# A change to a kernel

A Trainium2 kernel in raw Bass. Each change is traced through the code before it is run; then its result is given, and at the end why.

## The inputs

From the reference program:

~~~python
kernel_name = 'mk_recurrent_d1_jaxref_r4_8a5df0'
~~~

The reference program's inputs, by name, type and shape:

~~~text
L0_attn_hidden_states: float32 [8, 512, 512]
L0_attn_Wqkv_w: float32 [4096, 512]
L0_attn_Wqkv_b: float32 [4096]
L0_attn_lambda_q1: float32 [128]
L0_attn_lambda_k1: float32 [128]
L0_attn_lambda_q2: float32 [128]
L0_attn_lambda_k2: float32 [128]
L0_attn_subln_w: float32 [256]
L0_attn_out_w: float32 [512, 2048]
L0_attn_out_b: float32 [512]
L0_ffn_weight: float32 [512, 512]
L0_ffn_bias: float32 [512]
~~~

## The kernel

This version passes the check below. Parts that the changes do not touch are left out, as marked.

~~~python
import math
from collections import namedtuple
from contextlib import ExitStack
import concourse.bass as bass
from concourse import mybir
F32 = mybir.dt.float32
F16 = mybir.dt.float16
BF16 = mybir.dt.bfloat16
I32 = mybir.dt.int32
ALU = mybir.AluOpType
ACT = mybir.ActivationFunctionType
AX = mybir.AxisListType
MAX_REDUCE = bass.bass_isa.ReduceOp.max
P = 128
B, S, HID = 8, 512, 512
NT = S // P
NC = HID // P
G = 4
CH = 4096
D = 128
E = 2 * D
QC, KC, VC = 0, 16, 24
OC = 16
STEPS = 8
NS = G * STEPS
LAYER = 1
LAMBDA_INIT = 0.8 - 0.6 * math.exp(-0.3 * LAYER)
EPS = 1e-5
HID_ROOT = math.sqrt(HID) * 1.001
EXP_MASK = 0x7F800000
X_SCALE = 16.0
ON_SCALE = 2.0 ** 11
# ... lines 33 to 81 stand in the diff
    n = hi = v = ffn = 0
    rows = []
    for b in range(-1, B):
        steps = schedule(b > 0, b < B - 1) if b >= 0 else [PROLOGUE]
        for step in steps:
            row = []
            for kind, g, j in step:
                gate = 4 * b + j
# ... lines 90 to 97 left out
FIRST, PLAN, FILLS = plan()
assert len(FIRST) % 2 == 0
END = [Fill("out", 0, k, FILLS + k - (NT - 2), 0, 0, 0, 0, (B - 1) * NT + k) for k in (NT - 2, NT - 1)]
NSTEPS = B * NS
def place(n):
    return n // NS, n % NS // STEPS, n % STEPS, (n % STEPS // 2 + 1) * P
def fill_of(kind, b, g, j):
    rows = [FIRST, *PLAN]
    lo = max(0, b * NS + 1 - (NS // 4 if g == 0 and kind in ("q", "k", "v", "xT") else 0) - (2 if kind == "xT" else 0))
    for row in rows[lo:lo + NS + NS // 4]:
        for f in row:
            if (f.kind, f.g, f.j) == (kind, g, j):
                return f.n
    raise KeyError((kind, b, g, j))
# ... lines 112 to 124 left out
def build(nc, x_d, wqkv_d, bqkv_d, lq1_d, lk1_d, lq2_d, lk2_d, sub_d, ow_d, ob_d, fw_d, fb_d, out_d):
    x_v = x_d.rearrange("b (k p) h -> b p k h", p=P)
    out_v = out_d.rearrange("b (k p) h -> b p k h", p=P)
    ctx = ExitStack()
    with ctx:
        def sb(name, shape, dt):
            return ctx.enter_context(nc.sbuf_tensor(name, shape, dt))
        def sem(name):
            return ctx.enter_context(nc.semaphore(name))
# ... lines 134 to 136 left out
        xT = sb("xT", [P, 2, NC, S], F16)
# ... lines 138 to 140 left out
        qkv16 = qkv[:].bitcast(F16).rearrange("p (u n) -> p u n", u=2)
        qT = [qkv16[:, u, 0:4096].rearrange("p (s c t) -> p s c t", s=2, c=4) for u in range(2)]
        kT = [qkv16[:, u, 4096:6144].rearrange("p (s c t) -> p s c t", s=2, c=2) for u in range(2)]
        vv = [qkv16[:, u, 6144:8192].rearrange("p (s k e) -> p s k e", s=2, k=NT) for u in range(2)]
        xin = sb("xin", [P, NT, HID], F32)
        aq = sb("aq", [P, NT, HID], BF16)
# ... lines 147 to 160 stand in the diff
        vbias = sb("vbias", [P, G, E], F32)
        obias = sb("obias", [P, HID], F32)
        fbias = sb("fbias", [P, HID], F32)
# ... lines 164 to 170 stand in the diff
        scl = sb("scl", [P, G, 8], F32)
        bsc = sb("bsc", [P, G, 8], F32)
        ssc = sb("ssc", [P, 16], F32)
        small = sb("small", [P, 64], F32)
        neglam, sigma, cout = small[:, 0:1], small[:, 1:2], small[:, 2:3]
        eg = small[:, 4:8]
        subs = small[:, 8:10]
        minushalf = small[:, 10:11]
        eps = small[:, 11:12]
        apart = small[:, 40:41]
# ... lines 181 to 195 stand in the diff
        am = sb("am", [P, 3, 16], F32)
        ps = ctx.enter_context(nc.psum_tensor("ps", [P, 8, 512], F32))
        fbank = [ps[:, 0, :], ps[:, 1, :]]
        sc_ps = [ps[:, 2:4, :], ps[:, 4:6, :]]
        o_ps = [ps[:, 6, 0:E], ps[:, 7, 0:E]]
# ... lines 201 to 205 left out
        ld_fw = sem("ld_fw")
        ld_x = sem("ld_x")
        ld_res = sem("ld_res")
        res_free = sem("res_free")
        consts = sem("consts")
# ... lines 211 to 219 left out
        su_hi = sem("su_hi")
        su_free = sem("su_free")
# ... lines 222 to 234 stand in the diff
        var_done = sem("var_done")
        norm_done = sem("norm_done")
        on_hi = sem("on_hi")
        on_lo = sem("on_lo")
        oT_done = [sem(f"oT_done{h}") for h in range(2)]
        fill_done = sem("fill_done")
# ... lines 241 to 243 left out
        v_lo = sem("v_lo")
        tanh_done = sem("tanh_done")
        tanh_one = sem("tanh_one")
        gate_done = sem("gate_done")
        gated = sem("gated")
        summed = sem("summed")
        stat1 = sem("stat1")
        stat2 = sem("stat2")
# ... lines 252 to 254 left out
        xn_done = sem("xn_done")
        q_link = sem("q_link")
        step_done = sem("step_done")
        q_added = sem("q_added")
        round_done = sem("round_done")
        q_done = sem("q_done")
        block = ctx.enter_context(nc.Block())
        def wait(eng, s, value):
            if isinstance(value, int) and value <= 0:
                return
            eng.wait_ge(s, value)
        def slot(kind, n):
            t = n if kind == "w" else n + 4
            base = qkv if t < 8 else heads
# ... lines 269 to 281 left out
        def _(sp):
# ... lines 283 to 289 left out
            for n, v in enumerate((lq1_d, lk1_d, lq2_d, lk2_d)):
                sp.dma_start(lam4[:, n * D:(n + 1) * D], v.partition_broadcast(P)).then_inc(ld_lam, 16)
# ... lines 292 to 295 left out
            sp.dma_start(obias[:], ob_d.partition_broadcast(P)).then_inc(ld_bias, 16)
            sp.dma_start(fbias[:], fb_d.partition_broadcast(P)).then_inc(ld_bias, 16)
            for n in range(4, 16):
                load_w(n)
            sp.dma_start(gate[:], fw_d.rearrange("(k p) h -> p k h", p=P)).then_inc(ld_fw, 16)
            for n in range(8):
                sp.wait_ge(su_sq, n // 4 + 2)
                sp.wait_ge(su_pe, 2 * (n + 5))
                nb, half = n // 2, n % 2
                sp.dma_start(slot("o", n), ow_d[nb * P:(nb + 1) * P, half * 1024:(half + 1) * 1024]
                             .rearrange("p (a n) -> p a n", a=2)).then_inc(ld_ow[n], 16)
# ... lines 307 to 315 stand in the diff
                wait(sp, on_lo, n + 1)
                if b and g == 0:
                    sp.wait_ge(fill_done, fill_of("out", b, 0, i) + 1)
                c = 4 * g + 2 * h
                sp.dma_start_transpose(oT[:, c:c + 2, :, i * P:(i + 1) * P].rearrange("p c s t -> p (c s) t"),
                                       on[:, h].rearrange("p c s t -> p (c s t)")).then_inc(oT_done[h], 16)
            def residual(b, k):
                sp.dma_start(xres[:], x_v[b, :, k, :]).then_inc(ld_res, 16)
# ... lines 324 to 339 stand in the diff
                        residual(b - 1, (s - 1) // 2)
                if b == B - 1 and s == LAST_STEP:
                    residual(b, 0)
# ... lines 343 to 352 stand in the diff
                    residual(B - 1, k)
                store(B - 1, k)
            sp.wait_ge(res_free, 16 + 16 * B * NT)
        @block.tensor
        def _(pe):
            mm, tr = nc.tensor.matmul, nc.tensor.transpose
            def split3(out, pairs, start=True, stop=True):
                n = len(pairs)
                for j, ((ah, al), (bh, bl)) in enumerate(pairs):
                    mm(out, ah, bh, start=start and j == 0, stop=False)
                    mm(out, ah, bl, start=False, stop=False)
                    last = mm(out, al, bh, start=False, stop=stop and j == n - 1)
                return last
            def fill(f):
                kind, g, j = f.kind, f.g, f.j
                wait(pe, fill_free, f.n - 1)
# ... lines 369 to 385 left out
                elif kind in ("aT", "wT"):
                    src = aq[:, j, :] if kind == "aT" else gate[:, j, :].bitcast(BF16)
# ... lines 388 to 392 left out
                else:
# ... lines 394 to 396 left out
                    first, end = LAST_PIECES[j][g] if kind == "last" else (0, OC)
# ... lines 398 to 402 left out
                    if end == OC:
                        for h in range(2):
                            pe.wait_ge(oT_done[h], 16 * (heads_in + (G - 1) * NT))
                        last = split3(bank, pairs[OC - 4:], start=False)
                last.then_inc(fill_done, 1)
            def scores(n):
                b, g, r, w = place(n)
# ... lines 410 to 416 stand in the diff
                    out = sc_ps[n % 2][:, m, 0:w]
                    qh, ql = q[:, 0, 2 * h + m, tok], q[:, 1, 2 * h + m, tok]
                    mm(out, qh, k[:, 0, m, 0:w], start=True, stop=False)
                    mm(out, qh, k[:, 1, m, 0:w], start=False, stop=False)
                    last = mm(out, ql, k[:, 0, m, 0:w], start=False, stop=True)
# ... lines 422 to 436 stand in the diff
            for kind, n in setup_order():
                if kind == "fill":
                    if n < NT:
                        pe.wait_ge(xn_done, n + 1)
                    elif n == NT:
# ... lines 442 to 445 left out
                if kind == "scores":
                    pe.wait_ge(fill_free, len(PROLOGUE) - 4)
                    scores(0)
                    continue
# ... lines 450 to 456 stand in the diff
                wait(pe, su_free, m - (SETUP_BANKS - 1))
                for c in range(4):
                    last = tr(setup_bank(m)[:, c * P:(c + 1) * P], slot(kind, n // 2)[:, n % 2, c * P:(c + 1) * P], ident[:])
# ... lines 460 to 474 stand in the diff
                        pe.wait_ge(fill_free, fill_of("aT", b, 0, f.j) + 1)
                    fill(f)
                attend(n)
            for f in END:
                fill(f)
        @block.scalar
        def _(act):
            run = nc.scalar.activation
            act.wait_ge(su_req, 1)
            run(lamv[:, 2:4], lamv[:, 0:2], ACT.Exp).then_inc(su_exp, 1)
# ... lines 485 to 499 left out
            def o_square(t):
                act.wait_ge(ld_ow[t], 16)
                nb, c0 = t // 2, t % 2 * 8
                ins = run(wout[:, 0, c0:c0 + 8, nb * P:(nb + 1) * P],
                          slot("o", t).rearrange("p a (c n) -> p (a c) n", n=P), ACT.Square,
                          accum_out=oamax[:, t:t + 1])
# ... lines 506 to 516 left out
            def fill(f):
                kind, g, j, n = f.kind, f.g, f.j, f.n
                bank = fbank[n % 2]
                if kind in ("q", "k"):
                    act.wait_ge(fill_done, n + 1)
                    run(dst(kind, g, j, 0), bank, ACT.Identity, bias=bsc[:, g, scol(kind, g, j):scol(kind, g, j) + 1])\
                        .then_inc(fill_hi, 1)
                elif kind == "xT":
                    act.wait_ge(fill_done, n + 1)
                    run(xT[:, 0, :, j * P:(j + 1) * P], bank.rearrange("p (a n) -> p a n", a=NC),
                        ACT.Copy, scale=X_SCALE).then_inc(fill_hi, 1)
                elif kind == "v":
                    act.wait_ge(fill_free, n + 1)
                    run(vv[g % 2][:, 0, 2 * j:2 * j + 2, :], v32[:], ACT.Copy).then_inc(v_hi, 1)
                elif kind == "ffn":
                    act.wait_ge(fill_free, n + 1)
                    wait(act, gate_done, f.gate)
                    wait(act, v_lo, f.v)
# ... lines 535 to 553 stand in the diff
                    .then_inc(sq_done, 1)
            def normalised(n):
                h = n % 2
# ... lines 557 to 563 stand in the diff
                if kind == "fill":
                    fill(FIRST[n])
                elif kind == "w":
                    if n >= WB - 8:
                        o_square(n - (WB - 8))
                    elif n % 8 < 4:
                        for a in range(2):
                            square(n // 8 * 8 + 8 + 2 * (n % 8) + a)
                    w_high(n)
# ... lines 573 to 591 stand in the diff
            normalised(NSTEPS - 1)
        @block.vector
        def _(dve):
            ts, tt, stt = nc.vector.tensor_scalar, nc.vector.tensor_tensor, nc.vector.scalar_tensor_tensor
# ... lines 596 to 600 left out
            def power_scale(out, value, power, done=None):
                link(ts(value, value, 2.0 ** -30, None, ALU.max))
                link(ts(value.bitcast(I32), value.bitcast(I32), EXP_MASK, None, ALU.bitwise_and))
                last = ts(out.bitcast(I32), value.bitcast(I32), -1.0, float((254 + power) << 23), ALU.mult, ALU.add)
                if done is not None:
# ... lines 606 to 619 stand in the diff
                elif op == 2:
                    wait(dve, q_link, base + 2)
                    ts(bits[:, 1, :], bits[:, 0, :], EXP_MASK, None, ALU.bitwise_and).then_inc(q_link, 1)
                    wait(dve, q_link, base + 3)
# ... lines 624 to 638 stand in the diff
            for c0, c1, col in ((KC, 8, 0), (QC, 16, 2), (VC, 8, 6)):
                last = nc.vector.tensor_copy(bgrp[:, :, col:col + c1 // G],
                                             bT[:, c0:c0 + c1].rearrange("p (g c) -> p g c", g=G))
            link(last)
            link(stt(out=babs, in0=bgrp, scalar=-1.0, in1=bgrp, op0=ALU.mult, op1=ALU.max))
# ... lines 644 to 695 left out
            nc.vector.tensor_reduce(out=lamv[:, 0:2], in_=lam2[:, 0:2 * D].rearrange("p (m d) -> p m d", m=2),
                                    axis=AX.X, op=ALU.add).then_inc(su_req, 1)
            def lambdas():
                dve.wait_ge(su_exp, 1)
                link(tt(lamv[:, 4:5], lamv[:, 2:3], lamv[:, 3:4], ALU.subtract))
                link(ts(lamv[:, 5:6], lamv[:, 4:5], LAMBDA_INIT, None, ALU.add))
                link(ts(neglam, lamv[:, 5:6], -1.0, None, ALU.mult))
# ... lines 703 to 724 stand in the diff
                if kind in ("q", "k"):
                    dve.wait_ge(fill_hi, f.hi + 1)
                    c = scol(kind, g, j)
                    stt(out=dst(kind, g, j, 1), in0=bank, scalar=bsc[:, g, c:c + 1], in1=dst(kind, g, j, 0),
                        op0=ALU.add, op1=ALU.subtract).then_inc(fill_free, 1)
                elif kind == "xT":
                    dve.wait_ge(fill_hi, f.hi + 1)
                    tok = slice(j * P, (j + 1) * P)
                    stt(out=xT[:, 1, :, tok], in0=bank.rearrange("p (a n) -> p a n", a=NC), scalar=X_SCALE,
                        in1=xT[:, 0, :, tok], op0=ALU.mult, op1=ALU.subtract).then_inc(fill_free, 1)
                elif kind == "v":
                    dve.wait_ge(fill_done, n + 1)
                    wait(dve, v_lo, f.v)
                    wait(dve, gate_done, f.ffn)
                    tt(v32[:], bank.rearrange("p (a e) -> p a e", a=2),
                       vbias[:, g, :].unsqueeze(1).broadcast_to([P, 2, E]), ALU.add).then_inc(fill_free, 1)
                elif kind == "aT":
                    dve.wait_ge(fill_done, n + 1)
                    nc.vector.tensor_copy(aqT[:].rearrange("p a n -> p (a n)"), bank.bitcast(BF16)[:, 0:HID])\
                        .then_inc(fill_free, 1)
                elif kind == "wT":
                    dve.wait_ge(fill_done, n + 1)
                    nc.vector.tensor_copy(wffn[:, :, j * P:(j + 1) * P],
                                          bank.bitcast(BF16)[:, 0:HID].rearrange("p (a n) -> p a n", a=NC))\
                        .then_inc(fill_free, 1)
                elif kind == "ffn":
                    dve.wait_ge(fill_done, n + 1)
                    wait(dve, gated, f.gate - NT + 1)
                    tt(gate[:, j, :], bank, fbias[:], ALU.add).then_inc(fill_free, 1)
                elif kind == "last" and LAST_PIECES[j][g][1] < OC:
                    dve.wait_ge(fill_done, n + 1)
                    nc.vector.memset(apart, 0.0).then_inc(fill_free, 1)
                else:
                    dve.wait_ge(fill_done, n + 1)
                    dve.wait_ge(res_free, 16 * (f.out + 1))
                    stt(out=res[:], in0=bank, scalar=cout, in1=obias[:], op0=ALU.mult, op1=ALU.add)\
                        .then_inc(fill_free, 1)
            def maxima(n, m):
                b, g, r, w = place(n)
                u = n % 2
                dve.wait_ge(scores_done, n + 1)
                c = 4 * g + 2 * (r % 2) + m
                sc = sc_ps[u][:, m, 0:w]
                nc.vector.tensor_tensor_reduce(sc, sc, mask[:, S - w:S], ssc[:, c:c + 1], BIG, ALU.add, ALU.min,
# ... lines 769 to 797 stand in the diff
                ts(xin[:, k, :], xin[:, k, :], mv[:, 0:1], rstd[:, 1:2], ALU.subtract, ALU.mult).then_inc(xn_done, 1)
            dve.wait_ge(ld_bias, 48)
            dve.wait_ge(res_free, 16)
            for kind, n in setup_order():
                if kind == "fill":
                    fill(FIRST[n])
                    if n == len(PROLOGUE) - 2:
                        o_bound()
                elif kind == "scores":
# ... lines 807 to 853 stand in the diff
        @block.gpsimd
        def _(pool):
            pt = nc.gpsimd.tensor_tensor
            for m in (ident, identb, mask):
                nc.gpsimd.memset(m[:], 0.0).then_inc(consts, 1)
            pool.wait_ge(consts, 3)
            for m in (ident, identb):
                nc.gpsimd.affine_select(out=m[:], in_=m[:], compare_op=ALU.not_equal, fill=1.0, base=0,
# ... lines 862 to 876 stand in the diff
                wait(pool, veps, n + 1)
                pt(rstd[:, 1:2], rstd[:, 0:1], minushalf, ALU.pow).then_inc(rstd_done, 1)
            def normalise(k, n):
                pt(xin[:, k, :], xin[:, k, :], mv[:, 0:1].broadcast_to([P, HID]), ALU.subtract).then_inc(centred, 1)
                wait(pool, rstd_done, n + 1)
                wait(pool, centred, n - (NT - 1))
                pt(xin[:, k, :], xin[:, k, :], rstd[:, 1:2].broadcast_to([P, HID]), ALU.mult).then_inc(xn_done, 1)
# ... lines 884 to 888 left out
            def bounds(g):
# ... lines 890 to 893 left out
                link(pt(b, b, root_hid.broadcast_to([P, 8]), ALU.mult))
                link(pt(b, b, babs[:, g, :], ALU.add))
                nc.gpsimd.partition_all_reduce(amax[:, g, :], b, P, MAX_REDUCE).then_inc(su_red, 1)
            for k in range(NT):
                root(k)
# ... lines 899 to 906 stand in the diff
                   ALU.subtract).then_inc(v_lo, 1)
            v_low(0, 0, 0)
            pool.wait_ge(su_req, 2)
            link(pt(otmp[:, 0:1], otmp[:, 0:1], half, ALU.pow))
            nc.gpsimd.partition_all_reduce(otmp[:, 2:4], otmp[:, 0:2], P, MAX_REDUCE).then_inc(su_red, 1)
            v_low(0, 1, 1)
            def gating(f):
                pool.wait_ge(tanh_done, f.gate + 1)
                pt(t2, t2, one.broadcast_to([P, HID]), ALU.add).then_inc(tanh_one, 1)
                pool.wait_ge(tanh_one, f.gate + 1)
                pt(gate[:, f.j, :], t2, gate[:, f.j, :], ALU.mult).then_inc(gate_done, 1)
            def finish(f):
                pool.wait_ge(fill_free, f.n + 1)
                pt(res[:], res[:], gate[:, f.j, :], ALU.mult).then_inc(gated, 1)
                pool.wait_ge(gated, f.out + 1)
                pool.wait_ge(ld_res, (f.out + 1) * 16)
# ... lines 923 to 943 stand in the diff
                    norm_of(n - 1)
                    for f in PLAN[n - 1]:
                        if f.kind == "ffn":
# ... lines 947 to 966 stand in the diff
                    finish(f)
_INS = ["L0_attn_hidden_states", "L0_attn_Wqkv_w", "L0_attn_Wqkv_b", "L0_attn_lambda_q1", "L0_attn_lambda_k1",
# ... lines 969 to 985 left out
~~~

## The check

Each version is built for the chip and then run in the instruction-level simulator with its race detector on. The run must end, and the outputs must be finite and agree with the reference within bounds. A version can fail by a data race, a semaphore race, a deadlock, NaN or inf, wrong values, a read of memory that it has not written, or a refusal by the build. The simulator fills memory that was never written with NaN and refuses most reads of bytes that still belong to an earlier tile. The race detector takes semaphore waits and drains, with what follows from them, as order. Queue order serves between TensorE's matmuls and transposes, except in the row-tile case below; on another engine it does not order a compute instruction's write after an earlier compute instruction's read, whatever the distance. It also counts as data races, when nothing orders them, two engines on one PSUM bank and 32-partition quadrant, reads included; two matmuls from different row tiles of one tiling mode into one bank and quadrant; and two Pool instructions in which different Q7 cores both read or both write the same 16 partitions, the cores being counted from each operand's start partition. A wait on an engine's compute instruction covers its earlier compute instructions. Most reads of SBUF or PSUM bytes last written under another tensor's name are refused, padding included.

## Change 1, to the kernel above

~~~diff
--- before.py
+++ after.py
@@ -33,49 +33,48 @@
 SQ_SCALE = 2.0 ** -4 / ON_SCALE
 MASKED = -2.0 ** 126
 BIG = 2.0 ** 127
+AHEAD = 2
+PH = 4 - AHEAD
 ROUND = (22 << 23) + (1 << 22)
 QUANT = 6
 QLINKS = 5
-PREP = 2 + QUANT
-NORM_STEPS = [9, 12, 15, 18]
-QUANT_STEPS = [12, 17, 23, 27]
-PREP_AT = [(0, 0), (0, 1)] + [(0, 1), (1, 1), (2, 1), (2, 2), (3, 2), (4, 2)]
-ROUND_AT = 3
+QUANT_AT = {(s, slot): [(k + a, op) for a, op in ops] for s, k in ((1, 0), (3, 2)) for slot, ops in (
+    ("maxima", [(0, 0), (0, 1), (0, 2), (0, 3)]),
+    ("projected", [(0, 4), (0, 5), (1, 0), (1, 1), (1, 2), (1, 3)]),
+    ("end", [(1, 4), (1, 5)]))}
+NORM_AT = {(5, "projected"): 0, (5, "end"): 1, (7, "projected"): 2, (7, "end"): 3}
+X_STEP = 4
+W_STEP = STEPS
+PROJ_AT = range(STEPS)
 PROJ = [("k", 0), ("k", 1), ("q", 0), ("q", 1), ("q", 2), ("q", 3), ("v", 0), ("v", 1)]
 LAST_PIECES = [[(0, 1), (1, 2), (2, 3), (3, 4), (4, 6), (6, 9), (9, 12), (12, 16)], [(0, 16)]]
 LAST_STEP = 3 * STEPS - 2
 def schedule(has_prev, has_next):
     steps = [[] for _ in range(NS)]
     for g in (1, 2, 3):
-        at = range(STEPS) if g < 3 else (0, 0, 1, 1, 2, 3, 4, 5)
+        at = PROJ_AT if g < 3 else (0, 0, 1, 1, 2, 3, 4, 5)
         for s, (kind, j) in zip(at, PROJ):
             steps[(g - 1) * STEPS + s].append((kind, g, j))
     for k in range(NT):
         if has_prev:
             steps[2 * k + 1].append(("out", 0, k))
-        first = STEPS if has_next else LAST_STEP
+        first = LAST_STEP if not has_next else STEPS if has_prev else W_STEP + 6
         steps[first + 2 * k].append(("aT", 0, k))
         steps[first + 2 * k + 1].append(("ffn", 0, k))
     if not has_prev:
         for k in range(NT):
-            steps[2 * k + 2].insert(0, ("wT", 0, k))
+            steps[W_STEP + 2 + k].insert(0, ("wT", 0, k))
     if has_next:
         last = 3 * STEPS
         for k in range(NT):
             steps[last - 2 + k // 2].append(("xT", 0, k))
-        for s, (kind, j) in enumerate(PROJ):
+        for s, (kind, j) in zip(PROJ_AT, PROJ):
             steps[last + s].append((kind, 0, j))
     else:
         pieces = [(k, p) for k in range(NT - 2) for p in range(len(LAST_PIECES[k]))]
         for s, (k, p) in enumerate(pieces):
             steps[LAST_STEP + s].insert(0, ("last", p, k))
     return steps
-def prep_share(s, slot):
-    return [(k, op) for k in range(NT) for op in range(PREP)
-            if PREP_AT[op] == (s - (NORM_STEPS if op < 2 else QUANT_STEPS)[k], slot)]
-def weight_share(s, slot):
-    at = {(0, 0): (0, 1), (0, 1): (2,), (0, 2): (3,), (1, 2): (4, 5)}
-    return [(s // 2, op) for op in at.get((s % 2, slot), ())] if s < 2 * NT else []
 PROLOGUE = [("xT", 0, k) for k in range(NT)] + [(kind, 0, j) for kind, j in PROJ]
 Fill = namedtuple("Fill", "kind g j n hi v ffn gate out")
 def plan():
@@ -147,14 +146,13 @@
         aqT = sb("aqT", [P, NC, P], BF16)
         gate = sb("gate", [P, NT, HID], F32)
         pp = sb("pp", [P, S], F32)
-        ph = sb("ph", [P, 2, 2 * S], F16)
-        pT = sb("pT", [P, 2, 2 * NT, P], F16)
+        ph = sb("ph", [P, PH, 2 * S], F16)
+        pT = sb("pT", [P, AHEAD, 2 * NT, P], F16)
         on = sb("on", [P, 2, 2, 2, P], F16)
         junk = sb("junk", [P, E], BF16)
         v32 = sb("v32", [P, 2, E], F32)
         res = sb("res", [P, HID], F32)
         xres = sb("xres", [P, HID], F32)
-        q1, q2 = res, xres
         ident = sb("ident", [P, P], F32)
         identb = sb("identb", [P, P], BF16)
         mask = sb("mask", [P, S], BF16)
@@ -164,7 +162,7 @@
         bnat = v32[0:34, 0, 0:P]
         lam4, lam2 = pp, v32[:, 1, :]
         t2 = v32[:].rearrange("p a e -> p (a e)")
-        spare = ph[:, 1, :].bitcast(F32)
+        spare = pT[:, 1, :, :].rearrange("p c t -> p (c t)").bitcast(F32)
         bT = spare[:, 0:34]
         babs, bgrp, bound = [spare[:, 64 + 32 * t:96 + 32 * t].rearrange("p (g c) -> p g c", g=G) for t in range(3)]
         amax = sb("amax", [P, G, 8], F32)
@@ -181,15 +179,17 @@
         half = small[:, 41:42]
         root_hid = small[:, 42:43]
         one = small[:, 43:44]
+        minusone = small[:, 44:45]
         oamax = small[:, 12:20]
         lamv = small[:, 24:32]
         otmp = small[:, 32:40]
         ebias = sb("ebias", [P, 2, 2], F32)
-        psum_l = sb("psum_l", [P, 4, 2], F32)
+        psum_l = sb("psum_l", [P, 6, 2], F32)
         recip = sb("recip", [P, 1], F32)
+        var = sb("var", [P, 1], F32)
         coef = sb("coef", [P, 2], F32)
         sumsq = sb("sumsq", [P, 2], F32)
-        norm = sb("norm", [P, 4, 4], F32)
+        norm = sb("norm", [P, 6, 2], F32)
         stats = sb("stats", [P, 6], F32)
         mv = sb("mv", [P, 2], F32)
         rstd = sb("rstd", [P, 2], F32)
@@ -222,13 +222,12 @@
         scores_done = sem("scores_done")
         max_done = sem("max_done")
         exp_done = sem("exp_done")
-        l2_done = sem("l2_done")
         recip_done = sem("recip_done")
         coef_done = sem("coef_done")
         comb_done = sem("comb_done")
         ph_hi = sem("ph_hi")
         ph_lo = sem("ph_lo")
-        pT_done = [sem(f"pT_done{u}") for u in range(2)]
+        pT_done = [sem(f"pT_done{u}") for u in range(AHEAD)]
         pv_done = sem("pv_done")
         sq_done = sem("sq_done")
         eps_done = sem("eps_done")
@@ -307,9 +306,9 @@
             def transpose_p(n):
                 w = place(n)[3]
                 wait(sp, ph_lo, n + 1)
-                wait(sp, pv_done, n - 1)
-                sp.dma_start_transpose(pT[:, n % 2, 0:2 * w // P, :], ph[:, n % 2, 0:2 * w])\
-                  .then_inc(pT_done[n % 2], 16)
+                wait(sp, pv_done, n - AHEAD + 1)
+                sp.dma_start_transpose(pT[:, n % AHEAD, 0:2 * w // P, :], ph[:, n % PH, 0:2 * w])\
+                  .then_inc(pT_done[n % AHEAD], 16)
             def transpose_o(n):
                 b, g, r, _ = place(n)
                 i, h = r // 2, r % 2
@@ -324,16 +323,21 @@
             def store(b, k):
                 sp.wait_ge(summed, b * NT + k + 1)
                 sp.dma_start(out_v[b, :, k, :], res[:]).then_inc(res_free, 16)
-            transpose_p(0)
+            for n in range(AHEAD - 1):
+                transpose_p(n)
             for n in range(NSTEPS):
                 b, s = n // NS, n % NS
-                if s == 0:
-                    sp.wait_ge(fill_done, fill_of("xT", b, 0, NT - 1) + 1)
+                if n + AHEAD - 1 < NSTEPS:
+                    transpose_p(n + AHEAD - 1)
+                if n:
+                    transpose_o(n - 1)
+                if s == X_STEP and b + 1 < B:
                     sp.wait_ge(q_done, b * NT + 2 * NT if b else NT)
-                    if b + 1 < B:
-                        sp.dma_start(xin[:], x_v[b + 1]).then_inc(ld_x, 16)
-                    if b:
-                        residual(b - 1, 0)
+                    sp.dma_start(xin[:], x_v[b + 1]).then_inc(ld_x, 16)
+                if s == 0 and b:
+                    if b == 1:
+                        sp.wait_ge(q_done, 2 * NT)
+                    residual(b - 1, 0)
                 if b and s in (3, 5, 7, 9):
                     store(b - 1, (s - 3) // 2)
                     if s < 9:
@@ -343,10 +347,6 @@
                 if b == B - 1 and s == NS - 1:
                     store(b, 0)
                     residual(b, 1)
-                if n + 1 < NSTEPS:
-                    transpose_p(n + 1)
-                if n:
-                    transpose_o(n - 1)
             transpose_o(NSTEPS - 1)
             for k in range(1, NT):
                 if k > 1:
@@ -410,7 +410,7 @@
                 i, h = r // 2, r % 2
                 if r < 2 and n >= 2:
                     pe.wait_ge(fill_free, fill_of("q", b, g, 2 * h + 1) + 1)
-                wait(pe, comb_done, n - 1)
+                wait(pe, ph_lo, n - 1)
                 for m in range(2):
                     q, k = qT[g % 2], kT[g % 2]
                     tok = slice(i * P, w)
@@ -422,15 +422,15 @@
                 last.then_inc(scores_done, 1)
             def attend(n):
                 b, g, r, w = place(n)
-                i, u = r // 2, n % 2
+                i, u, t = r // 2, n % 2, n % AHEAD
                 if r in (0, 4):
                     pe.wait_ge(v_lo, 8 * b + 2 * g + (1 if r == 0 else 2))
-                pe.wait_ge(pT_done[u], 16 * (n // 2 + 1))
+                pe.wait_ge(pT_done[t], 16 * (n // AHEAD + 1))
                 wait(pe, on_lo, n - 1)
                 v = vv[g % 2]
-                split3(o_ps[u], [((pT[:, u, k, :], pT[:, u, i + 1 + k, :]), (v[:, 0, k, :], v[:, 1, k, :]))
+                split3(o_ps[u], [((pT[:, t, k, :], pT[:, t, i + 1 + k, :]), (v[:, 0, k, :], v[:, 1, k, :]))
                                  for k in range(i + 1)]).then_inc(pv_done, 1)
-            pe.wait_ge(consts, 11)
+            pe.wait_ge(consts, 12)
             pe.wait_ge(ld_small, 32)
             tr(ps[:, 7, 0:34], bnat, ident[0:34, 0:34]).then_inc(su_bT, 1)
             pe.wait_ge(su_link, 1)
@@ -450,7 +450,8 @@
                 if kind == "ahead":
                     pe.wait_ge(su_free, WB + OB)
                     pe.wait_ge(fill_free, len(PROLOGUE) - 2)
-                    scores(1)
+                    for a in range(1, AHEAD):
+                        scores(a)
                     continue
                 m = n + (WB if kind == "o" else 0)
                 pe.wait_ge((ld_w if kind == "w" else ld_ow)[n // 2], 16)
@@ -460,15 +461,15 @@
                 last.then_inc(su_pe, 1)
             for n in range(NSTEPS):
                 b, s = n // NS, n % NS
-                if n + 2 < NSTEPS:
-                    scores(n + 2)
+                if n + AHEAD < NSTEPS:
+                    scores(n + AHEAD)
                 for f in PLAN[n]:
                     if f.kind == "xT":
                         pe.wait_ge(xn_done, (b + 1) * NT + f.j + 1)
                     elif f.kind == "k" and f.g == 0 and f.j == 0:
                         pe.wait_ge(fill_free, fill_of("xT", b + 1, 0, NT - 1) + 1)
                     elif f.kind == "aT":
-                        pe.wait_ge(q_done, b * NT + (NT if b else 0) + f.j + 1 + (0 if b else NT))
+                        pe.wait_ge(q_done, b * NT + (NT if b else 0) + f.j + 1)
                     elif f.kind == "wT":
                         pe.wait_ge(q_done, NT + f.j + 1)
                     elif f.kind == "ffn":
@@ -535,19 +536,20 @@
                     run(t2, gate[:, j, :], ACT.Tanh, scale=0.5).then_inc(tanh_done, 1)
             def exps(n):
                 u, w = n % 2, place(n)[3]
-                wait(act, l2_done, n - 3)
+                wait(act, eps_done, n - 5)
                 for a, m in enumerate((1, 0)):
                     act.wait_ge(max_done, 2 * n + a + 1)
                     sc = sc_ps[u][:, m, 0:w]
                     if m == 0:
-                        wait(act, ph_lo, n)
+                        wait(act, comb_done, n)
                     run(sc if m else pp[:, 0:w], sc, ACT.Exp, bias=ebias[:, u, m:m + 1], scale=-1.0,
-                        accum_out=psum_l[:, n % 4, m:m + 1]).then_inc(exp_done, 1)
+                        accum_out=psum_l[:, n % 6, m:m + 1]).then_inc(exp_done, 1)
             def p_hi(n):
                 u, w = n % 2, place(n)[3]
                 act.wait_ge(comb_done, n + 1)
-                wait(act, pT_done[u], 16 * (n // 2))
-                run(ph[:, u, 0:w], pp[:, 0:w], ACT.Copy, scale=sigma).then_inc(ph_hi, 1)
+                if n >= PH:
+                    act.wait_ge(pT_done[(n - PH) % AHEAD], 16 * ((n - PH) // AHEAD + 1))
+                run(ph[:, n % PH, 0:w], sc_ps[u][:, 1, 0:w], ACT.Copy, scale=sigma).then_inc(ph_hi, 1)
             def square_o(n):
                 act.wait_ge(pv_done, n + 1)
                 run(junk[:], o_ps[n % 2], ACT.Square, scale=SQ_SCALE, accum_out=sumsq[:, n % 2:n % 2 + 1])\
@@ -557,7 +559,7 @@
                 act.wait_ge(norm_done, n + 1)
                 wait(act, oT_done[h], 16 * (n // 2))
                 run(on[:, h, :, 0, :], o_ps[h].rearrange("p (c t) -> p c t", c=2), ACT.Copy,
-                    scale=norm[:, n % 4, 2:3]).then_inc(on_hi, 1)
+                    scale=norm[:, n % 6, 1:2]).then_inc(on_hi, 1)
             for n in range(8):
                 square(n)
             for kind, n in setup_order():
@@ -573,19 +575,20 @@
                 elif kind == "scores":
                     exps(0)
                 elif kind == "ahead":
-                    p_hi(0)
-                    exps(1)
+                    for a in range(1, AHEAD):
+                        p_hi(a - 1)
+                        exps(a)
                 else:
                     o_high(n)
             for n in range(NSTEPS):
                 if n:
                     square_o(n - 1)
-                if n + 1 < NSTEPS:
-                    p_hi(n + 1)
+                if n + AHEAD - 1 < NSTEPS:
+                    p_hi(n + AHEAD - 1)
                 if n:
                     normalised(n - 1)
-                if n + 2 < NSTEPS:
-                    exps(n + 2)
+                if n + AHEAD < NSTEPS:
+                    exps(n + AHEAD)
                 for f in PLAN[n]:
                     fill(f)
             square_o(NSTEPS - 1)
@@ -606,14 +609,15 @@
                     last.then_inc(done, 1)
                     last = nc.vector.memset(apart, 0.0)
                 link(last)
-            def quantise(op, src, out, n, base):
+            def quantise(op, src, q1, q2, out, n):
                 def blk(v):
                     return v.rearrange("p (a n) -> p a n", n=32)
                 def wide(v):
                     return v.unsqueeze(2).broadcast_to([P, 16, 32])
-                bits = am[:].bitcast(I32)
+                bits, base = am[:].bitcast(I32), n * QLINKS
                 if op == 0:
-                    ts(q1[:].bitcast(I32), src.bitcast(I32), EXP_MASK, None, ALU.bitwise_and).then_inc(q_link, 1)
+                    wait(dve, round_done, n)
+                    ts(q1.bitcast(I32), src.bitcast(I32), EXP_MASK, None, ALU.bitwise_and).then_inc(q_link, 1)
                 elif op == 1:
                     nc.vector.tensor_reduce(out=am[:, 0, :], in_=blk(src), axis=AX.X, op=ALU.max,
                                             apply_absolute_value=True).then_inc(q_link, 1)
@@ -624,15 +628,15 @@
                     ts(bits[:, 2, :], bits[:, 1, :], float(ROUND - (2 << 23)), None, ALU.add).then_inc(q_link, 1)
                 elif op == 3:
                     wait(dve, q_link, base + 4)
-                    stt(out=blk(q1[:].bitcast(I32)), in0=blk(q1[:].bitcast(I32)), scalar=float(ROUND),
+                    stt(out=blk(q1.bitcast(I32)), in0=blk(q1.bitcast(I32)), scalar=float(ROUND),
                         in1=wide(bits[:, 2, :]), op0=ALU.add, op1=ALU.max).then_inc(step_done, 1)
                 elif op == 4:
                     wait(dve, round_done, n + 1)
-                    stt(out=blk(q2[:]), in0=wide(am[:, 1, :]), scalar=1.5, in1=blk(q2[:]), op0=ALU.mult,
+                    stt(out=blk(q2), in0=wide(am[:, 1, :]), scalar=1.5, in1=blk(q2), op0=ALU.mult,
                         op1=ALU.min).then_inc(q_link, 1)
                 else:
                     wait(dve, q_link, base + 5)
-                    stt(out=blk(out), in0=wide(am[:, 1, :]), scalar=-1.5, in1=blk(q2[:]), op0=ALU.mult,
+                    stt(out=blk(out), in0=wide(am[:, 1, :]), scalar=-1.5, in1=blk(q2), op0=ALU.mult,
                         op1=ALU.max).then_inc(q_done, 1)
             dve.wait_ge(su_bT, 1)
             link(nc.vector.tensor_copy(bT, ps[:, 7, 0:34]))
@@ -703,22 +707,23 @@
                 link(tt(lamv[:, 6:7], lamv[:, 5:6], neglam, ALU.max))
                 link(ts(lamv[:, 7:8], lamv[:, 6:7], float(S), 1.0, ALU.mult, ALU.add))
                 power_scale(sigma, lamv[:, 7:8], 14)
-            def prepare(k, op, n, loaded, quant, base):
-                if op == 0:
-                    wait(dve, xn_done, n)
-                    if k == 0:
-                        wait(dve, ld_x, loaded)
-                    nc.vector.bn_stats(stats[:], xin[:, k, :]).then_inc(stat1, 1)
-                elif op == 1:
-                    wait(dve, stat1, n + 1)
-                    nc.vector.memset(apart, 0.0)
-                    nc.vector.bn_aggr(mv[:], stats[:]).then_inc(stat2, 1)
-                else:
-                    if op == 2:
-                        wait(dve, xn_done, n + 1)
-                        if k == 0:
-                            wait(dve, res_free, 16 * (n - NT + 1))
-                    quantise(op - 2, xin[:, k, :], aq[:, k, :], quant, base)
+            def layer_norm(k, n, loaded):
+                wait(dve, xn_done, n)
+                if k == 0:
+                    wait(dve, ld_x, loaded)
+                nc.vector.bn_stats(stats[:], xin[:, k, :]).then_inc(stat1, 1)
+                wait(dve, stat1, n + 1)
+                nc.vector.memset(apart, 0.0)
+                nc.vector.bn_aggr(mv[:], stats[:]).then_inc(stat2, 1)
+            def quantise_x(b, k, op):
+                if (k, op) == (0, 0):
+                    wait(dve, v_lo, STEPS * b + 2)
+                    wait(dve, gate_done, b * NT)
+                quantise(op, xin[:, k, :], t2 if b else res[:], xin[:, k, :], aq[:, k, :], b * NT + k + (NT if b else 0))
+            def quantise_w(k, op):
+                if (k, op) == (0, 0):
+                    dve.wait_ge(ld_fw, 16)
+                quantise(op, gate[:, k, :], res[:], xres[:], gate[:, k, :].bitcast(BF16)[:, 0:HID], NT + k)
             def fill(f):
                 kind, g, j, n = f.kind, f.g, f.j, f.n
                 bank = fbank[n % 2]
@@ -769,29 +774,22 @@
                                                ebias[:, u, m:m + 1]).then_inc(max_done, 1)
             def combine(n):
                 u, w = n % 2, place(n)[3]
-                l1, l2 = psum_l[:, n % 4, 0:1], psum_l[:, n % 4, 1:2]
-                dve.wait_ge(exp_done, 2 * n + 2)
-                nc.vector.reciprocal(recip[:], l2).then_inc(recip_done, 1)
-                dve.wait_ge(recip_done, n + 1)
-                stt(out=coef[:, u:u + 1], in0=recip[:], scalar=neglam, in1=l1, op0=ALU.mult, op1=ALU.mult)\
-                    .then_inc(coef_done, 1)
                 dve.wait_ge(coef_done, n + 1)
-                stt(out=pp[:, 0:w], in0=sc_ps[u][:, 1, 0:w], scalar=coef[:, u:u + 1], in1=pp[:, 0:w],
+                stt(out=sc_ps[u][:, 1, 0:w], in0=sc_ps[u][:, 1, 0:w], scalar=coef[:, u:u + 1], in1=pp[:, 0:w],
                     op0=ALU.mult, op1=ALU.add).then_inc(comb_done, 1)
             def p_lo(n):
                 u, w = n % 2, place(n)[3]
                 dve.wait_ge(ph_hi, n + 1)
-                stt(out=ph[:, u, w:2 * w], in0=pp[:, 0:w], scalar=sigma, in1=ph[:, u, 0:w],
+                stt(out=ph[:, n % PH, w:2 * w], in0=sc_ps[u][:, 1, 0:w], scalar=sigma, in1=ph[:, n % PH, 0:w],
                     op0=ALU.mult, op1=ALU.subtract).then_inc(ph_lo, 1)
             def normalised_lo(n):
                 h = n % 2
                 dve.wait_ge(on_hi, n + 1)
                 stt(out=on[:, h, :, 1, :], in0=o_ps[h].rearrange("p (c t) -> p c t", c=2),
-                    scalar=norm[:, n % 4, 2:3], in1=on[:, h, :, 0, :], op0=ALU.mult, op1=ALU.subtract)\
+                    scalar=norm[:, n % 6, 1:2], in1=on[:, h, :, 0, :], op0=ALU.mult, op1=ALU.subtract)\
                     .then_inc(on_lo, 1)
             for k in range(NT):
-                for op in range(2):
-                    prepare(k, op, k, 16, k, 0)
+                layer_norm(k, k, 16)
                 if k == 0:
                     lambdas()
                 dve.wait_ge(rstd_done, k + 1)
@@ -807,47 +805,48 @@
                     maxima(0, 1)
                     maxima(0, 0)
                 elif kind == "ahead":
-                    combine(0)
-                    maxima(1, 1)
-                    p_lo(0)
-                    maxima(1, 0)
+                    for a in range(1, AHEAD):
+                        combine(a - 1)
+                        maxima(a, 1)
+                        p_lo(a - 1)
+                        maxima(a, 0)
                 elif kind == "w":
                     if n % 8 == 0:
                         scales(n // 8)
                     w_low(n)
-                    k, at = divmod(n - 8, 6)
-                    if at in (0, 4) and 0 <= k < NT:
-                        for op in range(2, PREP - 2) if at == 0 else range(PREP - 2, PREP):
-                            prepare(k, op, k, 16, k, k * QLINKS)
                 else:
                     if n == 0:
                         o_scales()
                     o_low(n)
-            def prepare_some(b, s, slot):
-                for k, op in weight_share(s, slot) if b == 0 else ():
-                    if (k, op) == (0, 0):
-                        dve.wait_ge(ld_fw, 16)
-                    quantise(op, gate[:, k, :], gate[:, k, :].bitcast(BF16)[:, 0:HID], NT + k, (NT + k) * QLINKS)
-                for k, op in prep_share(s, slot) if b + 1 < B else ():
-                    prepare(k, op, b * NT + NT + k, (b + 2) * 16, b * NT + 2 * NT + k,
-                            QLINKS * (b * NT + 2 * NT + k))
+            def prepare(b, s, slot):
+                for k, op in QUANT_AT.get((s, slot), ()):
+                    quantise_x(b, k, op)
+                if b == 0 and W_STEP <= s < W_STEP + NT and slot != "projected":
+                    for op in range(4) if slot == "maxima" else range(4, QUANT):
+                        quantise_w(s - W_STEP, op)
+                if (s, slot) in NORM_AT and b + 1 < B:
+                    layer_norm(NORM_AT[s, slot], (b + 1) * NT + NORM_AT[s, slot], (b + 2) * 16)
             for n in range(NSTEPS):
                 b, s = n // NS, n % NS
-                if n + 1 < NSTEPS:
-                    combine(n + 1)
-                if n + 2 < NSTEPS:
-                    maxima(n + 2, 1)
-                if n + 1 < NSTEPS:
-                    p_lo(n + 1)
-                if n + 2 < NSTEPS:
-                    maxima(n + 2, 0)
-                prepare_some(b, s, 0)
+                if n + AHEAD - 1 < NSTEPS:
+                    combine(n + AHEAD - 1)
+                if n + AHEAD < NSTEPS:
+                    maxima(n + AHEAD, 1)
+                if n + AHEAD - 1 < NSTEPS:
+                    p_lo(n + AHEAD - 1)
+                if n + AHEAD < NSTEPS:
+                    maxima(n + AHEAD, 0)
+                prepare(b, s, "maxima")
                 if n:
                     normalised_lo(n - 1)
-                prepare_some(b, s, 1)
                 for f in PLAN[n]:
-                    fill(f)
-                prepare_some(b, s, 2)
+                    if f.kind != "out":
+                        fill(f)
+                prepare(b, s, "projected")
+                for f in PLAN[n]:
+                    if f.kind == "out":
+                        fill(f)
+                prepare(b, s, "end")
             normalised_lo(NSTEPS - 1)
             for f in END:
                 fill(f)
@@ -862,15 +861,15 @@
                                         pattern=[[-1, P]], channel_multiplier=1).then_inc(consts, 1)
             nc.gpsimd.affine_select(out=mask[:, S - P:S], in_=mask[:, S - P:S], compare_op=ALU.is_ge, fill=MASKED,
                                     base=0, pattern=[[-1, P]], channel_multiplier=1).then_inc(consts, 1)
-            for v, value in ((eps, EPS), (minushalf, -0.5), (half, 0.5), (root_hid, HID_ROOT), (one, 1.0)):
+            for v, value in ((eps, EPS), (minushalf, -0.5), (half, 0.5), (root_hid, HID_ROOT), (one, 1.0), (minusone, -1.0)):
                 nc.gpsimd.memset(v, value).then_inc(consts, 1)
             nc.gpsimd.memset(res[:], 0.0).then_inc(res_free, 16)
-            pool.wait_ge(consts, 11)
-            def round_off(src, n):
+            pool.wait_ge(consts, 12)
+            def round_off(src, q1, q2, n):
                 wait(pool, step_done, n + 1)
-                pt(q2[:], src, q1[:], ALU.add).then_inc(q_added, 1)
+                pt(q2, src, q1, ALU.add).then_inc(q_added, 1)
                 wait(pool, q_added, n + 1)
-                pt(q2[:], q2[:], q1[:], ALU.subtract).then_inc(round_done, 1)
+                pt(q2, q2, q1, ALU.subtract).then_inc(round_done, 1)
             def root(n):
                 wait(pool, stat2, n + 1)
                 pt(rstd[:, 0:1], mv[:, 1:2], eps, ALU.add).then_inc(veps, 1)
@@ -899,8 +898,11 @@
             bounds(0)
             for g in range(1, G):
                 bounds(g)
-                round_off(xin[:, g - 1, :], g - 1)
-            round_off(xin[:, NT - 1, :], NT - 1)
+            def round_x(b, k):
+                round_off(xin[:, k, :], t2 if b else res[:], xin[:, k, :], b * NT + k + (NT if b else 0))
+            def layer_norm(b, k):
+                root(b * NT + k)
+                normalise(k, b * NT + k)
             def v_low(g, j, nv):
                 pool.wait_ge(v_hi, nv + 1)
                 pt(vv[g % 2][:, 1, 2 * j:2 * j + 2, :], v32[:], vv[g % 2][:, 0, 2 * j:2 * j + 2, :],
@@ -923,21 +925,23 @@
                 pt(res[:], res[:], xres[:], ALU.add).then_inc(summed, 1)
             def eps_of(n):
                 g = place(n)[1]
-                l1, nr = psum_l[:, n % 4, 0:1], norm[:, n % 4, :]
+                l1, l2, nr = psum_l[:, n % 6, 0:1], psum_l[:, n % 6, 1:2], norm[:, n % 6, :]
                 pool.wait_ge(exp_done, 2 * n + 2)
-                wait(pool, on_lo, n - 3)
-                pt(nr[:, 0:1], l1, l1, ALU.mult).then_inc(l2_done, 1)
-                pool.wait_ge(l2_done, n + 1)
-                pt(nr[:, 3:4], nr[:, 0:1], eg[:, g:g + 1], ALU.mult).then_inc(eps_done, 1)
+                pt(recip[:], l2, minusone, ALU.pow).then_inc(recip_done, 1)
+                pool.wait_ge(recip_done, n + 1)
+                nc.gpsimd.tensor_scalar(coef[:, n % 2:n % 2 + 1], recip[:], l1, neglam, ALU.mult, ALU.mult)\
+                  .then_inc(coef_done, 1)
+                wait(pool, on_lo, n - 5)
+                nc.gpsimd.tensor_scalar(nr[:, 0:1], l1, l1, eg[:, g:g + 1], ALU.mult, ALU.mult).then_inc(eps_done, 1)
             def norm_of(n):
-                nr = norm[:, n % 4, :]
+                nr = norm[:, n % 6, :]
                 pool.wait_ge(sq_done, n + 1)
                 pool.wait_ge(eps_done, n + 1)
-                pt(nr[:, 1:2], nr[:, 3:4], sumsq[:, n % 2:n % 2 + 1], ALU.add).then_inc(var_done, 1)
+                pt(var[:], nr[:, 0:1], sumsq[:, n % 2:n % 2 + 1], ALU.add).then_inc(var_done, 1)
                 pool.wait_ge(var_done, n + 1)
-                pt(nr[:, 2:3], nr[:, 1:2], minushalf, ALU.pow).then_inc(norm_done, 1)
-            eps_of(0)
-            eps_of(1)
+                pt(nr[:, 1:2], var[:], minushalf, ALU.pow).then_inc(norm_done, 1)
+            for n in range(AHEAD):
+                eps_of(n)
             for n in range(NSTEPS):
                 b, s = n // NS, n % NS
                 if n:
@@ -947,20 +951,21 @@
                             gating(f)
                         elif f.kind == "out" or f.kind == "last" and LAST_PIECES[f.j][f.g][1] == OC:
                             finish(f)
-                if b == 0 and s % 2 == 1 and s < 2 * NT:
-                    round_off(gate[:, s // 2, :], NT + s // 2)
-                for k in range(NT) if b + 1 < B else ():
-                    if s == NORM_STEPS[k]:
-                        root(b * NT + NT + k)
-                    if s == NORM_STEPS[k] + 1:
-                        normalise(k, b * NT + NT + k)
-                    if s == QUANT_STEPS[k] + ROUND_AT:
-                        round_off(xin[:, k, :], b * NT + 2 * NT + k)
+                if s in (6, 8) and b + 1 < B:
+                    layer_norm(b + 1, s // 2 - 2 if s == 6 else 3)
+                if s in (1, 3):
+                    round_x(b, s - 1)
+                if b == 0 and W_STEP <= s < W_STEP + NT:
+                    round_off(gate[:, s - W_STEP, :], res[:], xres[:], NT + s - W_STEP)
                 for f in PLAN[n]:
                     if f.kind == "v":
                         v_low(f.g, f.j, f.v)
-                if n + 2 < NSTEPS:
-                    eps_of(n + 2)
+                if n + AHEAD < NSTEPS:
+                    eps_of(n + AHEAD)
+                if s in (1, 3):
+                    round_x(b, s)
+                if s in (5, 7) and b + 1 < B:
+                    layer_norm(b + 1, s - 5)
             norm_of(NSTEPS - 1)
             for f in [*PLAN[NSTEPS - 1], *END]:
                 if f.kind == "out" or f.kind == "last" and LAST_PIECES[f.j][f.g][1] == OC:
~~~

### Trace

1. Hunks in order.
 - Constants and `schedule`: `AHEAD = 2`, `PH = 2`. Quantising moves to steps 1 and 3, norms to 5 and 7, weights to 8..11. `LAST_STEP` stays 22.
 - Buffers: `ph` and `pT` keep two slots, `q1, q2` are no longer globals, `spare` moves to `pT[:, 1]`, `psum_l` and `norm` get six slots, `minusone` and `var` are new.
 - Semaphores: `l2_done` goes; `recip_done` and `coef_done` move to Pool.
 - SP: `transpose_p`/`transpose_o` move to the top of the step, ahead of loads, residuals and stores.
 - PE: scores wait on `ph_lo`; `consts` 12; `aT` waits lower counts for b=0.
 - ACT: `exps` waits on `eps_done` and `comb_done`; `p_hi` reads PSUM.
 - DVE: quantise operands change, `combine` writes PSUM in place, `out` fills come after the "projected" slot.
 - Pool: coef, eps and var arithmetic; new places for rounding and norms.

2. `consts`. Three memsets, two identity selects, one mask select and six small memsets give 12. PE and Pool wait 12. `small[:, 44:45]` overlaps no printed slice. Closed.

3. Coef on Pool. `tensor_scalar(coef, recip, l1, neglam)` has SBUF fp32 operands only, so the GpSimd ban on PSUM is not touched. Who orders `neglam`? DVE writes it in `lambdas()`, before `maxima(0, .)`; `exps(0)` waits `max_done`, and `eps_of(0)` waits `exp_done` 2. Closed.
 Can `recip` be overwritten while still being read? `eps_of(n)` waits `exp_done` 2n+2; `exps(n)` with m=0 waits `comb_done` n; `combine(n-1)` waits `coef_done` n, the very instruction that read it. The same chain puts `combine(n-2)` before the reuse of `coef[n % 2]`.

4. `var`. `norm_of(n)` writes it after `sq_done` n+1. ACT issues `square_o(n)` in iteration n+1, after `normalised(n-1)` waited `norm_done` n, which is the pow that reads `var`. Closed.
 `psum_l[n % 6]`: `exps(n)` waits `eps_done` n-5, so `eps_of(n-6)` is over. `norm[n % 6]`: `eps_of(n)` waits `on_lo` n-5. Both closed.

5. Combined P in PSUM. `combine(n)` reads `sc_ps[u][:, 1]` and `pp`, only one PSUM tensor input, and writes fp32, as the Trainium skill's PSUM page requires. `p_hi(n)` waits `comb_done` n+1, and `p_lo(n)` waits `ph_hi` n+1. `scores(n+2)` rewrites both banks after `ph_lo` n+1. At DVE iteration n, `maxima(n+2)` works on the other bank pair from `p_lo(n+1)`. The m=0 bank is free too, since `ph_lo` follows `comb_done`, `coef_done` and `exp_done`. `pp` is rewritten by `exps(n+1)` after `comb_done` n+1. No bank conflict.

6. `ph`/`pT`. `p_hi(n)` for n=2 waits `pT_done[0]` 16, so transpose 0 has read slot 0. `transpose_p(n)` waits `pv_done` n-1, so attend(n-2) has left the slot. `spare` in `pT[:, 1]` is first overwritten by `transpose_p(1)`, which waits `ph_lo` 2; that is after all of DVE's setup. Its 1024 F16 give 512 F32 per partition, while the printed views end at 160. Closed.

7. Quantise. n runs 0..3 (x, b=0), 4..7 (weights), then 8.. for b=1, so `base = n * QLINKS` matches five `q_link` increments each (op 0, op 1, two in op 2, op 4). In place on `xin`: Pool's first add waits `step_done` n+1, which covers DVE's op 0 and op 1 reads. `t2` for b=1 waits `v_lo` 10, which is 2 in setup, 6 in batch 0 and 2 for the next g=0, and `gate_done` 4. `res`/`xres` in batch 0 have no other user until `residual(0, 0)`, which waits `q_done` 8. `aT` for b=0 waits j+1 and `wT` waits 5+j; both counts agree.
 `round_x(b, 0)` comes before `eps_of` on Pool and `round_x(b, 1)` after. DVE has op 3 of k=0 in the "maxima" slot and of k=1 in "projected", so both come in time.

8. Norms. SP at s=4 waits `q_done` 4 (b=0) or 4b+8, reached at the end of DVE step 3. `layer_norm` k=0 at step 5 waits `ld_x`. k=1 at (5, end) needs `xn_done` from Pool's iteration 5; k=2 at step 7 needs iteration 6. No cycle here.

9. SP's new order against the stores, middle trip b=1, s=3. SP does `transpose_p(n+1)`, then `transpose_o(n-1)` waiting `on_lo` n, then `store(0, 0)`. DVE iteration n issues `normalised_lo(n-1)` before the fills, and the `out` fill with out=1 waits `res_free` 32 after it. The store and the fill that needs it share a step, so the store is reachable. Steps 5 and 7 are alike.

10. The last batch, b=7. `pieces` has eight entries for k=0 and one for k=1, so (1, 0) lands at `steps[LAST_STEP + 8]` = step 30, n = 254. `LAST_PIECES[1][0]` is (0, 16), so `LAST_PIECES[j][g][1] < OC` is false and the fill takes the `else` branch: `dve.wait_ge(res_free, 16 * (f.out + 1))`. The lines numbering `out` are left out, but `END` gives `(B - 1) * NT + k`, hence 30 for k=2; this fill is output 29 and needs 480.
 What supplies 480? The memset gives 16. The 28 stores of batches 0..6 give 448, in all 464. The missing 16 is `store(7, 0)`, in SP under `if b == B - 1 and s == NS - 1`, thus n = 255.

11. What precedes that store on SP at n=255? `n + AHEAD - 1 < NSTEPS` is 256 < 256, false, so there is no `transpose_p`. Then `if n: transpose_o(n - 1)` runs `transpose_o(254)`, whose first line is `wait(sp, on_lo, n + 1)` = 255. The 255th `on_lo` is `normalised_lo(254)`, issued by DVE in iteration 255 under `if n: normalised_lo(n - 1)`. DVE is still in iteration 254, at the fill waiting `res_free` 480; `last` is not `out`, so it is in the first fill loop, with nothing of iteration 255 issued.
 So DVE waits for SP's store, and SP waits for DVE's next iteration. Could the store be issued elsewhere? The loop after n=255 starts at k=1, and the s in (3, 5, 7, 9) branch stores b-1 only. The old order had `store(b, 0)` before `transpose_o(n - 1)`, with only `transpose_p(255)` ahead of it, which needs `p_lo(255)` in DVE iteration 254 before its fills. The move therefore makes the cycle.

12. Weighing. The arithmetic, PSUM reuse, ring depths and quantise counts traced above close by named waits, and no race or wrong value is found on the way to n=254. The cycle `res_free` 480 → `store(7, 0)` → `on_lo` 255 → DVE iteration 255 → `res_free` 480 depends on no timing. The forecast is a deadlock near the end of the last batch, with SP at n=255 and DVE at n=254.

Verdict before the run: it deadlocks (chance of passing: 3 in 100).

### Result

The version deadlocked.

~~~text
DeadlockException: Deadlock detected!
simulate(): machine quiescent with 9 timeline(s) still parked — deadlock:
  Core 0: DVE waits for SP, SP waits for DVE.
  Core 0: DVE is stuck at I-21577 (TensorScalarPtr, kernel.py:765): res_free (Sem130) is 464 and must be >= 480. SP I-1536 (DMACopy, kernel.py:325) would add 16, but comes 1 instruction after I-1534, where SP is stuck; 3 more instructions would add to it.
  Core 0: SP is stuck at I-1534 (DmaTransposeAnt, kernel.py:319): on_lo (Sem159) is 254 and must be >= 255. DVE I-21579 (TensorScalarPtr, kernel.py:788) would add 1, but comes 1 instruction after I-21577, where DVE is stuck; 1 more instruction would add to it.
  Core 0: PL is stuck at I-25242 (TensorTensor, kernel.py:922): fill_free (Sem164) is 392 and must be >= 393. DVE I-21577 (TensorScalarPtr, kernel.py:765) would add 1, but DVE is stuck at it; 2 more instructions would add to it.
  Core 0: ACT is stuck at I-17124 (EventSemaphore, just before kernel.py:561): norm_done (Sem157) is 255 and must be >= 256. PL I-25250 (TensorTensor, kernel.py:942) would add 1, but comes 5 instructions after I-25242, where PL is stuck.
  Core 0: PE is stuck at I-12555 (EventSemaphore, just before kernel.py:362): fill_free (Sem164) is 392 and must be >= 393. DVE I-21577 (TensorScalarPtr, kernel.py:765) would add 1, but DVE is stuck at it; 2 m
~~~

## Trying a fix

Steps 10 and 11 found this fault: `res_free` 464 of 480 is DVE's line, `on_lo` 254 of 255 SP's. `store(7, 0)` must be issued before `transpose_o(254)`; moving that one block keeps the new order elsewhere. PE's line is cut.

~~~diff
--- before.py
+++ after.py
@@ -330,4 +330,7 @@
                 if n + AHEAD - 1 < NSTEPS:
                     transpose_p(n + AHEAD - 1)
+                if b == B - 1 and s == NS - 1:
+                    store(b, 0)
+                    residual(b, 1)
                 if n:
                     transpose_o(n - 1)
@@ -345,7 +348,4 @@
                 if b == B - 1 and s == LAST_STEP:
                     residual(b, 0)
-                if b == B - 1 and s == NS - 1:
-                    store(b, 0)
-                    residual(b, 1)
             transpose_o(NSTEPS - 1)
             for k in range(1, NT):
~~~

At n=255 the store needs only `summed` 29. Pool has that, being already at the wait for the next output's fill. The store brings `res_free` to 480, DVE leaves its fill, and `residual(7, 1)` gives Pool its `ld_res`. `on_lo` 255 and 256 then follow, and the later stores keep their order. No count changes. The remaining risk is a race or wrong value that the deadlock hid. Chance of passing: 88 in 100.

The patched version passed the check.

The pass confirms that issuing `store(7, 0)` and `residual(7, 1)` before `transpose_o(254)` breaks the cycle and that no second fault lay behind it in this check; the patched version was not run on a chip. It cures the fault and adds no wait. It gives up the change's new SP order at n = 255 alone, where `transpose_o(254)` again follows the store. No other printed store needs moving.

## Why change 1 failed

A queue cannot pass its own wait, so two queues that each hold back the other's increment both stop. The rule comes from the code and the message. Before the change, SP issued `store(b, 0)` ahead of `transpose_o(n - 1)` in that iteration, which kept the cycle open. The Trainium skill's page on debugging hangs lists an unsatisfiable set of semaphore waits as a cause, so a chip would hang too (not run).

The trace in hindsight. The forecast before the run was right, and by the real cause; steps 10 and 11 decided it. One side remark in step 11 is false: that the old order had the store "with only `transpose_p(255)` ahead of it". Iteration 254 there also issued `transpose_o(253)` and its wait for `on_lo` 254; that is met by `normalised_lo(253)`, before the fills of DVE iteration 254, so the conclusion stands. Step 10 took output number 29 from `END` because the numbering lines are left out; the message's 480 agrees with it. The patched version keeps the coefficient, PSUM and ring changes, so its pass agrees with the closures of steps 2 to 9, without testing each reason given there.

To carry over. When a queue is reordered, take each instruction that gives an increment and now comes behind a wait, and find whether the increment that the wait needs depends, directly or through other queues, on the moved instruction's own. Do this for every iteration, the special cases of the first and last ones included.
